# A change to a kernel

A Trainium2 kernel in raw Bass. Each change is traced through the code before it is run; then its result is given, and at the end why.

## The inputs

From the reference program:

~~~python
kernel_name = 'mk_adj_ffn_d2_adj_r2_7a8c9c'
~~~

The reference program's inputs, by name, type and shape:

~~~text
x: float32 [2048, 128]
adj: int32 [2048, 2048]
L0_gnn_W: float32 [128, 128]
L0_gnn_b: float32 [128]
L0_gnn_a: float32 [4, 64]
L0_ffn_Wg: float32 [8, 128]
L0_ffn_bg: float32 [8]
L0_ffn_W1: float32 [8, 512, 128]
L0_ffn_b1: float32 [8, 512]
L0_ffn_W2: float32 [8, 128, 512]
L0_ffn_b2: float32 [8, 128]
L1_gnn_W: float32 [128, 128]
L1_gnn_a: float32 [64, 1]
L1_ffn_route_id: int32 [64]
L1_ffn_Wi: float32 [256, 128]
L1_ffn_bi: float32 [256]
L1_ffn_Wr: float32 [2, 16, 256, 256]
L1_ffn_br: float32 [2, 16, 256]
L1_ffn_Ws: float32 [2, 1, 256, 256]
L1_ffn_bs: float32 [2, 1, 256]
L1_ffn_Wo: float32 [128, 256]
L1_ffn_bo: float32 [128]
~~~

## The kernel

This version passes the check below. Parts that the changes do not touch are left out, as marked.

~~~python
from contextlib import ExitStack
import numpy as np
import concourse.bass as bass
from concourse import mybir
ALU = mybir.AluOpType
ACT = mybir.ActivationFunctionType
F32 = mybir.dt.float32
BF16 = mybir.dt.bfloat16
I32 = mybir.dt.int32
AX_X = mybir.AxisListType.X
RMAX = bass.bass_isa.ReduceOp.max
P = 128
N = 2048
T = N // P
CT = 4
C = T // CT
CW = CT * P
H = 4
DH = P // H
V1 = DH + 1
PARTS = 3
VW = PARTS * V1
QT = 4
Q = T // QT
E0 = 8
HC = 4
E1 = 16
HID = 256
KC = HID // P
L = 2
GRP = 32
GT = P // GRP
EPS = 1e-5
SLOPE = 0.2
BIG = 2.0 ** 40
SHIFT = 60.0
LIFT = 15.0
NEG = -3.0e38
XC = P + 2 * H
XM = XC + 1
class Count:
    def __init__(self):
        self.n, self.off, self.bank = {}, {}, {}
    def event(self, name, by=1):
        self.n[name] = self.n.get(name, 0) + by
        return self.at(name)
    def at(self, name):
        return self.off.get(name, 0) + self.n.get(name, 0)
    def fill(self, b, name):
        self.event(name)
        self.bank[b] = (name, self.n[name])
    def freed(self, b):
        name, n = self.bank[b]
        return name, self.off.get(name, 0) + n
    def enter(self, i, first, per):
        self.at_entry = dict(self.n), dict(self.off), dict(self.bank)
        for name, by in per.items():
            self.off[name] = (i - first) * by + self.off.get(name, 0)
    def leave(self, turns, per):
        n0, off0, bank0 = self.at_entry
        made = {name: n - n0.get(name, 0) for name, n in self.n.items() if n != n0.get(name, 0)}
        assert made == per, (made, per)
        for b, (name, n) in self.bank.items():
            assert bank0.get(b) in ((name, n), (name, n - per.get(name, 0))), (b, name)
        for name, by in per.items():
            self.off[name] = (turns - 1) * by + off0.get(name, 0)
def gnn_moe_stack(nc, a, out):
    with ExitStack() as ctx:
        def sb(name, shape, dt=F32):
            return ctx.enter_context(nc.sbuf_tensor(name, shape, dt))
        def sem(name):
            return ctx.enter_context(nc.semaphore(name))
# ... lines 73 to 75 left out
        hTc = sb("hTc", [P, CW])
        xn = sb("xn", [P, CT, P])
        odiv = sb("odiv", [P, CT, P])
        sbc = sb("sbc", [P, H, CW])
# ... lines 80 to 94 left out
        def in_arena(parts, *dims):
            n = int(np.prod(dims))
            at[0] += n
            return arena[0:parts, at[0] - n:at[0]]
# ... lines 99 to 114 left out
        reg_c = sb("reg_c", [P, 4096])
# ... lines 116 to 133 left out
        waited = sb("waited", [P, 1])
# ... lines 135 to 175 left out
        bank = [ctx.enter_context(nc.psum_tensor(f"bank{b}", [P, 512], F32)) for b in range(8)]
        bankb = [t[:, :].bitcast(BF16) for t in bank]
        full = [sem(f"bank{b}_full") for b in range(8)]
        s_x = [sem(f"x_chunk{c}_loaded") for c in range(C)]
        s_w = sem("first_projection_loaded")
# ... lines 181 to 195 left out
        s_arg = sem("exponents_ready")
        s_exp = sem("exponentials_ready")
        s_xb = sem("bias_added_to_chunk")
        s_split = sem("gpsimd_split_step_done")
# ... lines 200 to 222 left out
        NW = 4 + 2 * H + 2
        NW2 = 6 + 2 * PARTS
        NW1 = 5
        NC = 8
        ROWS = (range(6, 8), range(8, 10), range(10, 13), range(13, T))
        HB = (2, 3, 6, 7)
        BANK3 = 2 * C + C * E0
        BANK5 = C * (E0 // 2 + 1)
        FFN_Y = C * (E0 + 1)
        block = ctx.enter_context(nc.Block())
        def more(ap, n):
            return ap.unsqueeze(len(ap.shape)).to_broadcast([*ap.shape, n])
        def split(engine, h, then):
            f = uf[:, :, h, :, :]
            for b in range(2):
                engine.tensor_tensor(uf[:, :, h, b, 0:DH], whx0[:, :, h * DH:(h + 1) * DH],
                                     more(bd[:, :, h, b], DH), ALU.mult)
            then(engine.tensor_copy(uf[:, :, h, :, DH], bd[:, :, h, :]))
            then(engine.tensor_copy(u6[:, :, h, :, 0, :], f))
            then(engine.tensor_tensor(f, f, u6[:, :, h, :, 0, :], ALU.subtract))
            then(engine.tensor_copy(u6[:, :, h, :, 1, :], f))
            if h:
                engine.wait_ge(s_u, h)
            engine.tensor_tensor(u6[:, :, h, :, 2, :], f, u6[:, :, h, :, 1, :], ALU.subtract).then_inc(s_u, 1)
        @block.sync
        def _(sp):
# ... lines 249 to 252 left out
            with nc.allow_non_contiguous_dma(reason="small vectors"):
                for h in range(H):
                    for s in range(2):
                        src = a["ga0"][h:h + 1, :] if s == 0 else a["ga1"]
                        sp.dma_start(asel[s][h * DH:(h + 1) * DH, h:2 * H:H],
                                     src.rearrange("o (k d) -> (o d) k", k=2)).then_inc(s_w, 16)
# ... lines 259 to 270 left out
            def load_pair(c, h, wait):
                if wait:
                    sp.wait_ge(full[5], c * (H + 1) + (h if h >= 2 else h - 1))
                e = slice(2 * h, 2 * h + 2)
                sp.dma_start(w1[:, h % 2, :, :], a["w1T"][:, e, :]).then_inc(s_wp[h % 2], 16)
                sp.dma_start(w2[:, h % 2, :, :, :], a["w2T"][:, e, :, :]).then_inc(s_wp[h % 2], 16)
            for h in range(H):
                load_pair(0, h, h >= 2)
            with sp.Fori(1, C) as c:
                for h in range(H):
                    load_pair(c, h, True)
            sp.wait_ge(s_acc, FFN_Y)
            sp.dma_start(wiT, a["wiT"]).then_inc(s_w1, 16)
            sp.dma_start(bi, a["bi"]).then_inc(s_w1, 16)
            sp.dma_start(ws, a["wsT"]).then_inc(s_w1, 16)
            sp.dma_start(woT, a["woT"]).then_inc(s_w1, 16)
            sp.dma_start(bo, a["bo"].to_broadcast([P, P])).then_inc(s_w1, 16)
            def select(pair, wait):
                for r in range(2):
                    for l in range(L):
                        for g in range(GT):
                            s = (r * L + l) * GT + g
                            e = sp.value_load(route[0:1, bass.ds(pair * 2 * GT + r * GT + g, 1)], min_val=0,
                                              max_val=E1 - 1)
                            if wait:
                                sp.wait_ge(full[3 + 2 * r],
                                           (pair - 1) * (L + 1) + ((BANK5 if r else BANK3) + l + 1))
                            elif (r, l, g) == (1, 0, 0):
                                sp.wait_ge(full[1], C * H + 1)
                            sp.dma_start(wsel[:, s, :, :].rearrange("p k n -> p (k n)").unsqueeze(1),
                                         a["wrT"][:, l, bass.ds(e, 1), :]).then_inc(s_sel[s], 16)
            sp.wait_ge(s_u, H + C)
            sp.wait_ge(s_exp, 2 + C)
            select(0, False)
            with sp.Fori(1, T // 2) as pair:
                select(pair, True)
        @block.gpsimd
        def _(pool):
            nc.gpsimd.memset(ident[:, :], 0.0).then_inc(s_pool, 1)
            for m in (asel[0], asel[1]):
                nc.gpsimd.memset(m[:, :], 0.0).then_inc(s_const, 1)
            nc.gpsimd.memset(ones[:, :], 1.0).then_inc(s_const, 1)
            for i, v in enumerate((SHIFT, SLOPE * SHIFT, -SHIFT, -SLOPE * SHIFT)):
                last = nc.gpsimd.memset(consts[:, i:i + 1], v)
            last.then_inc(s_const, 1)
            nc.gpsimd.iota(first_i[:, :], pattern=[[-1, E0]], base=E0, channel_multiplier=0).then_inc(s_pool, 1)
            nc.gpsimd.iota(chan_i[:, :], pattern=[[0, 1]], base=0, channel_multiplier=1).then_inc(s_pool, 1)
            pool.wait_ge(s_pool, 3)
            nc.gpsimd.affine_select(out=ident[:, :], in_=ident[:, :], compare_op=ALU.not_equal, fill=1.0,
                                    base=0, pattern=[[-1, P]], channel_multiplier=1).then_inc(s_pool, 1)
            nc.gpsimd.tensor_copy(first_w[:, :], first_i[:, :]).then_inc(s_const, 1)
            nc.gpsimd.tensor_copy(chan[:, :], chan_i[:, :]).then_inc(s_const, 1)
            pool.wait_ge(s_pool, 4)
            nc.gpsimd.tensor_copy(identb[:, :], ident[:, :]).then_inc(s_const, 1)
            nc.gpsimd.memset(ysb[:, 0:2, :], 0.0)
            nc.gpsimd.memset(pmax[:, :], 0.0).then_inc(s_const, 1)
            def load_rows(r):
                if r >= 4:
                    pool.wait_ge(full[7], r - 3 + (0 if r < 8 else 2 if r < 12 else 3))
                pool.dma_start(adj[:, r % 4, :], a["adj"][r * P:(r + 1) * P, :]).then_inc(s_adj[r % 4], 16)
            pool.wait_ge(s_w, 16 * NW)
            for r in range(8):
                load_rows(r)
            for c in range(C):
                pool.wait_ge(s_xn, c + 1)
                xi = x[:, c * CT:(c + 1) * CT, :]
                nc.gpsimd.tensor_tensor(xi, xi, brow.unsqueeze(1).to_broadcast([P, CT, P]),
                                        ALU.add).then_inc(s_xb, 1)
            pool.wait_ge(s_pm, 1)
            nc.gpsimd.partition_all_reduce(gmax[:, :], pmax[:, :], P, RMAX).then_inc(s_gm, 1)
            pool.wait_ge(s_exp, 1)
            k = Count()
            def then(ins):
                ins.then_inc(s_split, 1)
                pool.wait_ge(s_split, k.event("split"))
            for h in range(1, H):
                split(nc.gpsimd, h, then)
                for r in {1: range(8, 10), 2: range(10, 12), 3: range(12, T)}[h]:
                    load_rows(r)
            pool.wait_ge(s_w2, 16 * NW2)
            then(nc.gpsimd.tensor_tensor(brs, brs, bsr, ALU.add))
            for g in range(1, P // GRP):
                then(nc.gpsimd.tensor_scalar(above_g[:, g - 1:g], chan[:, 0:1], float(g * GRP), -1.0, ALU.is_ge,
                                             ALU.mult))
            for g in range(1, PARTS):
                then(nc.gpsimd.tensor_copy(bpart, brs))
                then(nc.gpsimd.tensor_scalar(bpart, bpart, above_g[:, g - 1:g], None, ALU.mult))
                then(nc.gpsimd.tensor_tensor(brs, brs, bpart, ALU.add))
            nc.gpsimd.tensor_copy(bparts[:, :, :].rearrange("e l n -> e (l n)"), brs).then_inc(s_wc, 1)
            then(nc.gpsimd.tensor_scalar(above_g[:, :], above_g[:, :], float(GRP), None, ALU.mult))
            for g in range(1, P // GRP):
                then(nc.gpsimd.tensor_tensor(chan[:, :], chan[:, :], above_g[:, g - 1:g], ALU.add))
            for n in range(FFN_Y):
                c, e = divmod(n, E0 + 1)
                pool.wait_ge(ev["y"], n + 1)
                if e:
                    pool.wait_ge(s_acc, n)
                xi = x[:, c * CT:(c + 1) * CT, :]
                nc.gpsimd.tensor_tensor(xi, xi, ysb[:, e % 3, :].rearrange("p (t d) -> p t d", d=P),
                                        ALU.add).then_inc(s_acc, 1)
                if c == C - 1 and e in (2, 3, 5, E0):
                    g = (2, 3, 5, E0).index(e)
                    tiles = slice(g * CT, (g + 1) * CT)
                    pool.wait_ge(s_exp, 3 + g)
                    nc.gpsimd.tensor_tensor(v1[:, tiles, 0:P], whx1[:, tiles, 0:P],
                                            v1[:, tiles, P:P + 1].to_broadcast([P, CT, P]),
                                            ALU.mult).then_inc(s_u, 1)
            nc.gpsimd.tensor_copy(routef[:, :], route16[:, :]).then_inc(s_pool, 1)
            pool.wait_ge(s_pool, 5)
            nc.gpsimd.tensor_scalar(onehot[:, :], routef[:, :], chan[:, 0:1], None,
                                    ALU.is_equal).then_inc(s_pool, 1)
            pool.wait_ge(s_w1, 16 * NW1)
            for l in range(L):
                for kc in range(KC):
                    d = ws[:, l, kc * HID + kc * P:kc * HID + (kc + 1) * P]
                    nc.gpsimd.tensor_tensor(d, d, ident[:, :], ALU.add).then_inc(s_wc, 1)
            pool.wait_ge(s_pool, 6)
            outv = out.rearrange("(t p) d -> p t d", p=P)
            for c in range(C):
                nc.gpsimd.tensor_copy(ohx.rearrange("e (g i) -> e g i", i=GRP),
                                      more(onehot[:, c * CT * GT:(c + 1) * CT * GT], GRP)).then_inc(s_ohx, 1)
                pool.wait_ge(s_xn, 3 * C + c + 1)
                xi = x[:, c * CT:(c + 1) * CT, :]
                nc.gpsimd.tensor_tensor(xi, xi, bo.unsqueeze(1).to_broadcast([P, CT, P]),
                                        ALU.add).then_inc(s_xb, 1)
                pool.wait_ge(s_xb, C + c + 1)
                for i in range(CT):
                    pool.wait_ge(ev["y"], FFN_Y + c * CT + i + 1)
                    xi = x[:, c * CT + i, :]
                    nc.gpsimd.tensor_tensor(xi, xi, ysb[:, 0, i * P:(i + 1) * P], ALU.add).then_inc(s_acc, 1)
                pool.wait_ge(s_acc, FFN_Y + c * CT + CT)
                pool.dma_start(outv[:, c * CT:(c + 1) * CT, :],
                               x[:, c * CT:(c + 1) * CT, :]).then_inc(s_out, 16)
            pool.wait_ge(s_out, 16 * C)
        @block.tensor
        def _(pe):
            k = Count()
            mm = nc.tensor.matmul
            def use(b, event):
                if b in k.bank:
                    name, v = k.freed(b)
                    pe.wait_ge(ev[name], v)
                k.fill(b, event)
            def ln_transpose(b=6, src=xn):
                pe.wait_ge(s_xn, k.event("xn"))
                use(b, "hTc")
                for i in range(CT):
                    last = nc.tensor.transpose(bank[b][:, i * P:(i + 1) * P], src[:, i, :], ident[:, :])
                last.then_inc(full[b], 1)
            def normalised():
                pe.wait_ge(ev["hTc"], k.at("hTc"))
            def mask_rows(r):
                pe.wait_ge(s_adj[r % 4], 16 * (r // 4 + 1))
                for half in range(2):
                    b = 6 + half
                    use(b, "mask")
                    for j in range(T // 2):
                        jt = half * T // 2 + j
                        last = nc.tensor.transpose(bankb[b][:, j * P:(j + 1) * P],
                                                   adj[:, r % 4, jt * P:(jt + 1) * P], identb[:, :])
                    last.then_inc(full[b], 1)
            def project(s, c):
                pe.wait_ge(ev["hTc"], s * 2 * C + c + 1)
                for i in range(CT):
                    b = 2 + i // 2
                    if i % 2 == 0:
                        use(b, "proj")
                    t = c * CT + i
                    last = mm(bank[b][:, (i % 2) * XM:(i % 2) * XM + XC + s], hT[:, t * P:(t + 1) * P],
                              wxs[s][:, 0:XC + s], start=True, stop=True)
                    if i % 2:
                        last.then_inc(full[b], 1)
            def source_row(h, c):
                b = 6 + h % 2
                use(b, "rows")
                mm(bank[b][:, :], wrep[:, h, :], hT[:, bass.ts(c, CW)], start=True,
                   stop=True).then_inc(full[b], 1)
            def attend(h):
                use(0, "att")
                use(1, "att")
                for q in range(Q):
                    pe.wait_ge(s_ind, k.event("ind"))
                    for j in range(QT):
                        t = q * QT + j
                        for i in range(CT):
                            for b in range(2):
                                o = (i % 2) * 2 * VW + b * VW
                                last = mm(bank[i // 2][:, o:o + VW], ind[:, q, b, j, i * P:(i + 1) * P],
                                          u[:, (t * H + h) * 2 + b, :, :],
                                          start=(t == 0 and i % 2 == 0 and b == 0), stop=(t == T - 1),
                                          skip_group_check=True)
                            if t == T - 1 and i % 2:
                                last.then_inc(full[i // 2], 1)
                    if q < Q - 1:
                        last.then_inc(s_indf, 1)
            def scores():
                ln_transpose()
                normalised()
                use(4, "sc")
                for i in range(CT):
                    o = bank[4][:, i * E0:(i + 1) * E0]
                    mm(o, hTc[:, i * P:(i + 1) * P], wgT[:, :], start=True, stop=False)
                    last = mm(o, ones[0:1, :], bg[:, :], start=False, stop=True)
                last.then_inc(full[4], 1)
            def combine():
                pe.wait_ge(s_comb, k.event("comb"))
                use(6, "combT")
                for i in range(CT):
                    last = nc.tensor.transpose(bank[6][0:E0, i * P:(i + 1) * P], comb[:, i, :], ident[:, :])
                last.then_inc(full[6], 1)
                pe.wait_ge(ev["combT"], k.at("combT"))
                use(5, "y")
                for i in range(CT):
                    last = mm(bank[5][:, i * P:(i + 1) * P], combT[:, i, :], b2[:, :], start=True, stop=True)
                last.then_inc(full[5], 1)
            def first_layer(pair):
                s = pair % 2
                pe.wait_ge(s_wp[s], k.event(f"pair{s}", 32))
                for e in (2 * pair, 2 * pair + 1):
                    for c in range(HC):
                        b = HB[c]
                        use(b, "hid")
                        mm(bank[b][:, :], w1[:, s, e % 2, c * P:(c + 1) * P], hTc[:, :], start=True,
                           stop=True).then_inc(full[b], 1)
            def second_layer(pair):
                s = pair % 2
                for e in (2 * pair, 2 * pair + 1):
                    b = 4 + e % 2
                    use(b, "y")
                    pe.wait_ge(ev["hid"], k.at("hid") - (HC if e % 2 == 0 else 0))
                    for i in range(CT):
                        for c in range(HC):
                            last = mm(bank[b][:, i * P:(i + 1) * P], hid[:, e % 2, c, i * P:(i + 1) * P],
                                      w2[:, s, e % 2, c, :], start=(c == 0), stop=(c == HC - 1))
                    last.then_inc(full[b], 1)
            pe.wait_ge(s_const, NC)
            for r in range(CT):
                mask_rows(r)
                if r == 1:
                    ln_transpose(6, xn)
            pe.wait_ge(s_w, 16 * NW)
            pe.wait_ge(s_brep, 1)
            use(6, "ext")
            mm(bank[6][:, 0:8], wnat[0], asel[0][:, :], start=True, stop=True)
            mm(bank[6][:, 8:16], wnat[1], asel[1][:, :], start=True, stop=True)
            mm(bank[6][:, 16:24], brep, asel[0][:, :], start=True, stop=True).then_inc(full[6], 1)
            pe.wait_ge(ev["ext"], 1)
            for c in range(1, C + 1):
                if c < C:
                    ln_transpose((6, 4)[c % 2], (xn, odiv)[c % 2])
                project(0, c - 1)
            pe.wait_ge(s_rep, H)
            for h in range(H):
                source_row(h, 0)
            pe.wait_ge(s_wsq, 1)
            use(6, "bound")
            mm(bank[6][:, 0:2 * H + 1], ones[:, :], wsq[:, :], start=True, stop=True).then_inc(full[6], 1)
            for r in range(CT, CT + 2):
                mask_rows(r)
            for h in range(H):
                pe.wait_ge(s_u, h + 1)
                attend(h)
                source_row(h, 1)
                for r in ROWS[h]:
                    mask_rows(r)
            def chunk0(next_rows):
                scores()
                first_layer(0)
                for h in range(H):
                    attend(h)
                    source_row(h, next_rows)
                    if h:
                        first_layer(h)
                    second_layer(h)
                    if h == 0:
                        combine()
            pe.wait_ge(s_w2, 16 * NW2)
            chunk0(2)
            per = {"att": 8, "ind": 16, "rows": 4, "xn": 1, "hTc": 1, "sc": 1, "comb": 1, "combT": 1,
                   "hid": 32, "y": 9, "pair0": 64, "pair1": 64}
            with pe.Fori(2, C) as c:
                k.enter(c, 2, per)
                chunk0((c + 1) % C)
                k.leave(C - 2, per)
            def attend1(t, prob=prob, ready=s_prob):
                if t == 0:
                    use(0, "att")
                    use(1, "att")
                pe.wait_ge(ready, k.event("prob0" if ready is s_prob0 else "prob"))
                for i in range(CT):
                    b, o = (0, i * (P + 1)) if i < 3 else (1, 0)
                    last = mm(bank[b][:, o:o + P + 1], prob[:, t % 8, i * P:(i + 1) * P], v1[:, t, :],
                              start=(t == 0 and i in (0, 3)), stop=(t == T - 1), skip_group_check=True)
                    if t == T - 1 and i >= 2:
                        last.then_inc(full[b], 1)
                if t % QT == QT - 1 and t < T - 1:
                    last.then_inc(s_probf, 1)
            def ready(b):
                name, v = k.freed(b)
                pe.wait_ge(ev[name], v)
            def hidden(i):
                b = 2 + i % 2 * 2
                use(b, "htt")
                for m in range(KC):
                    last = mm(bank[b][:, m * P:(m + 1) * P], wiT[:, m * P:(m + 1) * P],
                              hTc[:, i * P:(i + 1) * P], start=True, stop=True)
                last.then_inc(full[b], 1)
            def layer(i, l):
                r, b = i % 2, 3 + i % 2 * 2
                o = bank[b][:, 0:HID]
                use(b, "htt")
# ... lines 582 to 586 left out
                for g in range(GT):
                    s = (r * L + l) * GT + g
                    pe.wait_ge(s_sel[s], k.event(f"sel{r}{l}{g}", 16))
                    for kc in range(KC):
                        c = kc * P + g * GRP
                        last = mm(bank[b][g * GRP:(g + 1) * GRP, 0:HID], htt[:, r, l, c:c + GRP],
                                  wsel[:, s, kc, :], start=False, stop=(kc == KC - 1),
                                  skip_group_check=True, tile_position=(0, g * GRP))
                last.then_inc(full[b], 1)
            def turn(i):
                b = 2 + i % 2 * 2
                ready(b + 1)
                use(b, "htt")
                for kc in range(KC):
                    last = nc.tensor.transpose(bank[b][:, kc * P:(kc + 1) * P],
                                               hn[:, i % 2, kc * P:(kc + 1) * P], ident[:, :])
                last.then_inc(full[b], 1)
            def output(i):
                r, b = i % 2, 3 + i % 2 * 2
                ready(b - 1)
                use(b, "y")
                for kc in range(KC):
                    last = mm(bank[b][:, 0:P], htt[:, r, L, kc * P:(kc + 1) * P], woT[:, kc, :],
                              start=(kc == 0), stop=(kc == KC - 1))
                last.then_inc(full[b], 1)
            def prepare1(c):
                ln_transpose()
                project(1, c)
                if c == 0:
                    pe.wait_ge(s_rep, 2 * H)
                if c < 2:
                    for h in range(H):
                        source_row(h, c)
            def quad(q):
                pe.wait_ge(s_u, H + 1 + q)
                for t in range(q * QT, (q + 1) * QT):
                    attend1(t, prob0, s_prob0)
# ... lines 624 to 639 left out
            def chunk1(next_rows):
                for t in range(QT):
                    attend1(t)
                ln_transpose()
                normalised()
                pe.wait_ge(s_ohx, k.event("ohx"))
# ... lines 646 to 659 left out
            chunk1(2)
            per = {"att": 2, "prob": 16, "rows": 4, "xn": 1, "hTc": 1, "ohx": 1, "htt": 20, "y": 4}
            per.update({f"sel{r}{l}{g}": 32 for r in range(2) for l in range(L) for g in range(GT)})
            with pe.Fori(2, C) as c:
                k.enter(c, 2, per)
                chunk1((c + 1) % C)
                k.leave(C - 2, per)
            ln_transpose()
            normalised()
            pe.wait_ge(s_ohx, k.event("ohx"))
# ... lines 670 to 681 left out
        def _(act):
            k = Count()
            af = nc.scalar.activation
            def got(b):
                act.wait_ge(full[b], k.event(f"full{b}"))
            def ln_out(c=None, b=6):
                got(b)
                af(hTc[:, :] if c is None else hT[:, c * CW:(c + 1) * CW], bank[b][:, :],
                   ACT.Copy).then_inc(ev["hTc"], 1)
            def mask_rows(r):
                for half in range(2):
                    b = 6 + half
                    got(b)
                    af(maskT[:, half * 8:(half + 1) * 8, r * P:(r + 1) * P],
                       bankb[b].rearrange("p (j i) -> p j i", i=P), ACT.Copy).then_inc(ev["mask"], 1)
            def project(whx, c):
                for half in range(2):
                    b = 2 + half
                    got(b)
                    n = whx.shape[2]
                    af(whx[:, c * CT + 2 * half:c * CT + 2 * half + 2, :],
                       bank[b][:, 0:2 * XM].rearrange("p (t k) -> p t k", t=2)[:, :, 0:n],
                       ACT.Copy).then_inc(ev["proj"], 1)
            def source_row(h):
                got(6 + h % 2)
                af(sbc[:, h, :], bank[6 + h % 2][:, :], ACT.Copy).then_inc(ev["rows"], 1)
            def source_rows1(parity):
                for h in range(H):
                    got(6 + h % 2)
                    af(rows1[:, bass.ds((parity * H + h) * CW, CW)], bank[6 + h % 2][:, :], ACT.Exp,
                       bias=nmx[:, h:h + 1], scale=SLOPE).then_inc(ev["rows"], 1)
            def sums(*widths):
                v = k.event("sums") - 1
                if not (isinstance(v, int) and v <= 0):
                    act.wait_ge(s_attf, v)
                o = 0
                for b, w in enumerate(widths):
                    got(b)
                    af(att[:, o:o + w], bank[b][:, 0:w], ACT.Copy).then_inc(ev["att"], 1)
                    o += w
            def y_slot(slots):
                v = k.event("y") - slots
                if not (isinstance(v, int) and v <= 0):
                    act.wait_ge(s_acc, v)
            def scores():
                ln_out()
                got(4)
                af(sc[:, :, :], bank[4][:, 0:CT * E0].rearrange("p (t e) -> p t e", e=E0),
                   ACT.Copy).then_inc(ev["sc"], 1)
            def gate():
                act.wait_ge(s_gap, k.event("gap"))
                af(gst[:, 3, :], gst[:, 2, :], ACT.Exp).then_inc(s_gex, 1)
            def combine():
                got(6)
                af(combT[:, :, :], bank[6][0:E0, :].rearrange("p (t i) -> p t i", i=P),
                   ACT.Copy).then_inc(ev["combT"], 1)
                y_slot(3)
                got(5)
                af(ysb[:, 2, :], bank[5][:, :], ACT.Copy).then_inc(ev["y"], 1)
            def first_layer(pair):
                for e in (2 * pair, 2 * pair + 1):
                    for c in range(HC):
                        got(HB[c])
                        af(hid[:, e % 2, c, :], bank[HB[c]][:, :], ACT.Relu,
                           bias=b1[:, e, c:c + 1]).then_inc(ev["hid"], 1)
            def second_layer(e):
                if e == 0:
                    act.wait_ge(s_comb, k.event("comb"))
                y_slot(3)
                got(4 + e % 2)
                for i in range(CT):
                    last = af(ysb[:, (e if e < 2 else e + 1) % 3, i * P:(i + 1) * P],
                              bank[4 + e % 2][:, i * P:(i + 1) * P], ACT.Copy, scale=comb[:, i, e:e + 1])
                last.then_inc(ev["y"], 1)
            with nc.allow_non_contiguous_dma(reason="small vectors"):
                act.dma_start(bcol[:, :], a["gb0"].rearrange("o k -> k o")).then_inc(s_w, 16)
            for s in range(2):
                act.dma_start(wnat[s], a[f"gW{s}"]).then_inc(s_w, 16)
                act.dma_start(wxs[s][:, 0:P], a[f"gWT{s}"]).then_inc(s_w, 16)
            act.dma_start(brow, a["gb0"].to_broadcast([P, P])).then_inc(s_w, 16)
            for r in range(CT):
                mask_rows(r)
                if r == 1:
                    ln_out(0)
            got(6)
            af(wxs[0][:, P:XC], bank[6][:, 0:8], ACT.Copy)
            af(wxs[1][:, P:XC], bank[6][:, 8:16], ACT.Copy)
            af(bac[:, :], bank[6][:, 16:24], ACT.Copy).then_inc(ev["ext"], 1)
            for c in range(1, C + 1):
                if c < C:
                    ln_out(c, (6, 4)[c % 2])
                project(whx0, c - 1)
            for h in range(H):
                source_row(h)
            got(6)
            af(wnorm[:, :], bank[6][:, 0:2 * H + 1], ACT.Copy).then_inc(ev["bound"], 1)
            act.wait_ge(s_arg, 1)
            af(bd[:, :, :, 0], dsh[:, :, :], ACT.Exp, bias=consts[:, 0:1])
            af(bd[:, :, :, 1], dsh[:, :, :], ACT.Exp, bias=consts[:, 1:2], scale=SLOPE).then_inc(s_exp, 1)
            act.wait_ge(s_arg, 2)
            af(ab[:, :, :, 0], arg[:, :, :, 0], ACT.Exp, bias=consts[:, 2:3])
            af(ab[:, :, :, 1], arg[:, :, :, 1], ACT.Exp, bias=consts[:, 3:4]).then_inc(s_exp, 1)
            def above(n, h, q):
                if isinstance(n, int) and n == 0:
                    pass
                elif q < Q - 1:
                    act.wait_ge(s_indf, n * (Q - 1) + (q + 1 - (Q - 1)))
                else:
                    act.wait_ge(full[1], n)
                for j in range(QT):
                    last = af(ind[:, q, 1, j, :], sbc[:, h, :], ACT.Relu, bias=nd[:, q * QT + j, h:h + 1],
                              scale=BIG)
                last.then_inc(s_above, 1)
            def head(c, h):
                above(c * H + h + 1, (h + 1) % H, 1)
                sums(4 * VW, 4 * VW)
                source_row(h)
            for q in range(1, Q):
                above(0, 0, q)
                if q < 3:
                    mask_rows(CT + q - 1)
            act.wait_ge(s_xb, C)
            for h in range(H):
                head(0, h)
                if h == 2:
                    act.wait_ge(s_u, H)
                rows = list(ROWS[h])
                for q in (2, 3):
                    for r in rows[q - 2:q - 1]:
                        mask_rows(r)
                    above(h + 1, (h + 1) % H, q)
                for r in rows[2:]:
                    mask_rows(r)
            per = {"sums": 4, "full0": 4, "full1": 4, "full6": 12, "full7": 10, "full4": 5, "gap": 1, "comb": 1,
                   "full5": 5, "y": 9, "full2": 8, "full3": 8}
            act.wait_ge(s_w2, 16 * NW2)
            act.wait_ge(s_wc, 1)
            def chunk0(c):
                scores()
                first_layer(0)
                gate()
                for h in range(H):
                    head(c, h)
                    if h:
                        first_layer(h)
                    for e in (2 * h, 2 * h + 1):
                        above(c * H + h + 1, (h + 1) % H, 2 + e % 2)
                        second_layer(e)
                    if h == 0:
                        combine()
            chunk0(1)
            with act.Fori(2, C) as c:
                k.enter(c, 2, per)
                chunk0(c)
                k.leave(C - 2, per)
            def prepare1(c):
                tiles = slice(c * CT, (c + 1) * CT)
                ln_out(c)
                project(whx1, c)
                act.wait_ge(ev["proj"], 2 * C + 2 * (c + 1))
                act.wait_ge(s_nmx, 1)
                for h in range(H):
                    af(nd[:, tiles, h], whx1[:, tiles, P + H + h], ACT.Exp, bias=nmx[:, h:h + 1], scale=-SLOPE)
                af(v1[:, tiles, P], whx1[:, tiles, XC], ACT.Exp, bias=nmx[:, H:H + 1]).then_inc(s_exp, 1)
                if c < 2:
                    source_rows1(c)
            scores()
            for h in range(H):
                first_layer(h)
                if h == 0:
                    gate()
                elif h < 3:
                    prepare1(h)
                for e in (2 * h, 2 * h + 1):
# ... lines 856 to 861 left out
            def hidden(i):
                b = 2 + i % 2 * 2
                got(b)
                for m in range(KC):
                    last = af(htt[:, i % 2, 0, m * P:(m + 1) * P], bank[b][:, m * P:(m + 1) * P], ACT.Relu,
                              bias=bi[:, m:m + 1])
                last.then_inc(ev["htt"], 1)
            def layer(i):
                b = 3 + i % 2 * 2
                got(b)
                af(hn[:, i % 2, :], bank[b][:, 0:HID], ACT.Relu).then_inc(ev["htt"], 1)
            def turn(i, l):
                b = 2 + i % 2 * 2
                got(b)
                af(htt[:, i % 2, l + 1, :], bank[b][:, 0:HID], ACT.Copy).then_inc(ev["htt"], 1)
            def output(i):
                b = 3 + i % 2 * 2
                y_slot(CT)
                got(b)
                af(ysb[:, 0, i * P:(i + 1) * P], bank[b][:, 0:P], ACT.Copy).then_inc(ev["y"], 1)
            per = {"sums": 1, "full0": 1, "full1": 1, "full6": 3, "full7": 2, "full2": 6, "full3": 6,
                   "full4": 6, "full5": 6, "y": 4}
            with act.Fori(1, C) as c:
                k.enter(c, 1, per)
                ln_out()
                hidden(0)
                for i in range(CT):
# ... lines 889 to 899 left out
                k.leave(C - 1, per)
            ln_out()
            for i in range(0, CT, 2):
                pair = (i, i + 1)
# ... lines 904 to 913 left out
        def _(dve):
            k = Count()
            v = nc.vector
            def then(ins):
                ins.then_inc(s_dve, 1)
                dve.wait_ge(s_dve, k.event("dve"))
            def statistics(t0, at=0):
                for i in range(CT):
                    last = v.bn_stats(out=halves[:, at + i, :], in_=x[:, t0 + i, :])
                return last
            def moments_of(n):
                mean = [halves[:, 0:n, 1], halves[:, 0:n, 4]]
                v.tensor_tensor(step[:, 0:n], mean[0], mean[1], ALU.subtract)
                v.tensor_tensor(means[:, 0:n], mean[0], mean[1], ALU.add)
                then(v.tensor_tensor(var[:, 0:n], halves[:, 0:n, 2], halves[:, 0:n, 5], ALU.add))
                v.tensor_scalar(means[:, 0:n], means[:, 0:n], 0.5, None, ALU.mult)
                then(v.tensor_tensor(step[:, 0:n], step[:, 0:n], step[:, 0:n], ALU.mult))
                then(v.scalar_tensor_tensor(var[:, 0:n], step[:, 0:n], P / 4.0, var[:, 0:n], ALU.mult, ALU.add))
            def deviations(n):
                moments_of(n)
                then(v.tensor_scalar(var[:, 0:n], var[:, 0:n], 1.0 / P, EPS, ALU.mult, ALU.add))
                inverse_root(n)
            def scale(t0, to=xn, at=0):
                for i in range(CT):
                    last = v.tensor_scalar(to[:, i, :], x[:, t0 + i, :], means[:, at + i:at + i + 1],
                                           rstd[:, at + i:at + i + 1], ALU.subtract, ALU.mult)
                last.then_inc(s_xn, 1)
            def inverse_root(n):
                v.tensor_scalar(nhalf[:, 0:n], var[:, 0:n], -0.5, None, ALU.mult)
                then(v.tensor_scalar(rstd[:, 0:n].bitcast(I32), var[:, 0:n].bitcast(I32), -0.5, 1597463007.0,
                                     ALU.mult, ALU.add))
                for _ in range(3):
                    then(v.tensor_tensor(step[:, 0:n], rstd[:, 0:n], rstd[:, 0:n], ALU.mult))
                    then(v.tensor_tensor(step[:, 0:n], step[:, 0:n], nhalf[:, 0:n], ALU.mult))
                    then(v.scalar_tensor_tensor(rstd[:, 0:n], step[:, 0:n], 1.5, rstd[:, 0:n], ALU.add, ALU.mult))
            def norm(c, unit):
                dve.wait_ge(ev["hTc"], unit)
                if not isinstance(c, int):
                    v.memset(waited[:, :], 0.0)
                then(statistics(c * CT))
                deviations(CT)
                scale(c * CT)
# ... lines 956 to 960 left out
            for c in range(C):
                if c >= 2:
                    dve.wait_ge(ev["hTc"], c - 1)
                scale(c * CT, (xn, odiv)[c % 2], c * CT)
                if c == 0:
                    dve.wait_ge(s_const, NC)
                    dve.wait_ge(s_w, 16 * NW)
                    v.tensor_scalar(brep, ones[:, :], bcol[:, 0:1], None, ALU.mult).then_inc(s_brep, 1)
            dve.wait_ge(ev["ext"], 1)
            def replicate(s):
                for h in range(H):
                    v.tensor_scalar(wrep[:, h, :], ones[:, :], wxs[s][:, P + h:P + h + 1], None,
                                    ALU.mult).then_inc(s_rep, 1)
            replicate(0)
            wm = wxs[1][:, XC:XM]
            then(v.reduce_sum(wm, wxs[1][:, P + H:XC], AX_X))
            then(v.tensor_scalar(wm, wm, 1.0 / H, None, ALU.mult))
            v.tensor_tensor(wsq[:, :], wxs[1][:, P:XM], wxs[1][:, P:XM], ALU.mult).then_inc(s_wsq, 1)
            then(v.tensor_tensor(bsum[:, :], bac[:, 0:H], bac[:, H:2 * H], ALU.add))
            def indicate(c, h, quads=range(Q)):
                n = c * H + h
                cs = bass.ts(c, CW)
                for q in quads:
                    if q:
                        dve.wait_ge(s_above, n * (Q - 1) + q)
                        last = v.tensor_tensor(ind[:, q, 0, :, :], maskT[:, q * QT:(q + 1) * QT, cs],
                                               ind[:, q, 1, :, :], ALU.min)
                    else:
                        dve.wait_ge(ev["rows"], n + 1)
                        if not (isinstance(n, int) and n == 0):
                            dve.wait_ge(s_indf, (n - 1) * (Q - 1) + 1)
                        for t in range(QT):
                            last = v.scalar_tensor_tensor(ind[:, 0, 0, t, :], sbc[:, h, :], thr[:, t, h:h + 1],
                                                          maskT[:, t, cs], ALU.is_gt, ALU.mult)
                    last.then_inc(s_g, 1)
                    dve.wait_ge(s_g, n * Q + (q + 1))
                    v.tensor_tensor(ind[:, q, 1, :, :], maskT[:, q * QT:(q + 1) * QT, cs], ind[:, q, 0, :, :],
                                    ALU.subtract).then_inc(s_ind, 1)
            dve.wait_ge(ev["proj"], 2 * C)
            S0, D0 = whx0[:, :, P:P + H], whx0[:, :, P + H:P + 2 * H]
            then(v.tensor_tensor(nd[:, :, :], D0, bsum[:, :].unsqueeze(1).to_broadcast([P, T, H]), ALU.add))
            then(v.tensor_scalar(thr[:, :, :], nd[:, 0:QT, :], -1.0, None, ALU.mult))
            then(v.tensor_scalar(nd[:, :, :], nd[:, :, :], BIG, None, ALU.mult))
            v.tensor_reduce(pmax[:, :], D0.rearrange("p t h -> p h t"), AX_X, ALU.max).then_inc(s_pm, 1)
            dve.wait_ge(s_gm, 1)
            g0 = gmax[:, :].unsqueeze(1).to_broadcast([P, T, H])
            v.tensor_tensor(dsh[:, :, :], D0, g0, ALU.subtract).then_inc(s_arg, 1)
            then(v.tensor_tensor(gb[:, :], gmax[:, :], bsum[:, :], ALU.add))
            then(v.tensor_tensor(zt[:, :, :], S0, gb[:, :].unsqueeze(1).to_broadcast([P, T, H]), ALU.add))
            then(v.scalar_tensor_tensor(zm[:, :, :], zt[:, :, :], SLOPE, zt[:, :, :], ALU.mult, ALU.max))
            v.tensor_tensor(arg[:, :, :, 0], zt[:, :, :], zm[:, :, :], ALU.subtract)
            v.scalar_tensor_tensor(arg[:, :, :, 1], zt[:, :, :], SLOPE, zm[:, :, :], ALU.mult,
                                   ALU.subtract).then_inc(s_arg, 1)
            dve.wait_ge(ev["mask"], 2 * CT)
            indicate(0, 0, range(1))
            dve.wait_ge(s_exp, 1)
            split(v, 0, then)
            def merge(c, h):
                n = c * H + h
                dve.wait_ge(ev["att"], n * 2 + 2)
                a4 = att[:, :].rearrange("p (g s v) -> p g s v", s=PARTS, v=V1)
                then(v.tensor_tensor(red[:, :, :], a4[:, :, 1, :], a4[:, :, 2, :], ALU.add))
                v.tensor_tensor(red[:, :, :], red[:, :, :], a4[:, :, 0, :], ALU.add).then_inc(s_attf, 1)
                dve.wait_ge(s_attf, n + 1)
                dve.wait_ge(s_exp, 2)
                then(v.tensor_tensor(wred[:, :, :].rearrange("p (t b) v -> p t b v", b=2),
                                     red[:, :, :].rearrange("p (t b) v -> p t b v", b=2),
                                     more(ab[:, bass.ts(c, CT), h, :], V1), ALU.mult))
                w4 = wred[:, :, :].rearrange("p (t b) v -> p t b v", b=2)
                then(v.tensor_tensor(num[:, :, :], w4[:, :, 0, :], w4[:, :, 1, :], ALU.add))
                then(v.reciprocal(rden[:, :], num[:, :, DH]))
                then(v.tensor_tensor(odiv[:, :, 0:DH], num[:, :, 0:DH], more(rden[:, :], DH), ALU.mult))
                xo = x[:, bass.ts(c, CT), h * DH:(h + 1) * DH]
                then(v.tensor_tensor(xo, xo, odiv[:, :, 0:DH], ALU.add))
            def best(c, unit):
                dve.wait_ge(ev["sc"], unit - C + 1)
                fw = first_w[:, :].unsqueeze(1).to_broadcast([P, CT, E0])
                src = sc
                for r in range(2):
                    then(v.tensor_reduce(gst[:, r, :], src[:, :, :], AX_X, ALU.max))
                    then(v.tensor_tensor(key[:, :, :], src[:, :, :], more(gst[:, r, :], E0), ALU.is_equal))
                    then(v.tensor_tensor(key[:, :, :], key[:, :, :], fw, ALU.mult))
                    then(v.tensor_reduce(gst[:, 4, :], key[:, :, :], AX_X, ALU.max))
                    then(v.tensor_tensor(oh[:, r, :, :], key[:, :, :], more(gst[:, 4, :], E0), ALU.is_equal))
                    if r == 0:
                        then(v.scalar_tensor_tensor(sc2[:, :, :], oh[:, 0, :, :], NEG, sc[:, :, :], ALU.mult,
                                                    ALU.add))
                        src = sc2
                v.tensor_tensor(gst[:, 2, :], gst[:, 1, :], gst[:, 0, :], ALU.subtract).then_inc(s_gap, 1)
            def gate(c, unit):
                dve.wait_ge(s_gex, unit - C + 1)
                then(v.tensor_scalar(gst[:, 5, :], gst[:, 3, :], 1.0, None, ALU.add))
                then(v.reciprocal(gst[:, 6, :], gst[:, 5, :]))
                then(v.tensor_tensor(gst[:, 7, :], gst[:, 3, :], gst[:, 6, :], ALU.mult))
                v.tensor_tensor(key[:, :, :], oh[:, 1, :, :], more(gst[:, 7, :], E0), ALU.mult)
                then(v.tensor_tensor(sc2[:, :, :], oh[:, 0, :, :], more(gst[:, 6, :], E0), ALU.mult))
                v.tensor_tensor(comb[:, :, :], key[:, :, :], sc2[:, :, :], ALU.add).then_inc(s_comb, 1)
            for h in range(H):
                indicate(0, h, range(0 if h else 1, Q))
                if h == 1:
                    dve.wait_ge(s_xb, C)
                if h:
                    merge(0, h - 1)
            per = {"dve": 4 * 6 + 15 + 15}
            with dve.Fori(1, C) as c:
                k.enter(c, 1, per)
                merge(c - 1, H - 1)
                norm(c - 1, c - 1 + C)
                dve.wait_ge(ev["mask"], c * 2 * CT + 2 * CT)
                indicate(c, 0, range(2))
# ... lines 1071 to 1089 left out
            def norm1(c):
                dve.wait_ge(s_acc, (c + 1) * (E0 + 1))
                dve.wait_ge(ev["hTc"], 2 * C + c)
                then(statistics(c * CT))
                deviations(CT)
                scale(c * CT)
            def probabilities(c, first, quads, prob=prob, ready=s_prob):
                cs = bass.ts(c, CW)
                for q in quads:
                    if q >= 2:
                        dve.wait_ge(s_probf, c * (Q - 1) + (q - 1))
                    elif not first:
                        if q == 0:
                            dve.wait_ge(s_probf, c * (Q - 1))
                        else:
                            dve.wait_ge(full[1], c + C * H)
                    for h in range(H):
                        before = k.at("step") - QT
                        for j in range(QT):
# ... lines 1109 to 1111 left out
                            last = v.scalar_tensor_tensor(
                                prob[:, t % 8, :], rows1[:, bass.ds((c % 2 * H + h) * CW, CW)], nd[:, t, h:h + 1],
                                maskT[:, t, cs] if h == 0 else prob[:, t % 8, :], ALU.max, ALU.mult)
                            last.then_inc(s_step if h < H - 1 else ready, 1)
                        if h < H - 1:
                            k.event("step", QT)
            def merge1(c):
                dve.wait_ge(ev["att"], c * 2 + (2 * C * H + 2))
                a3 = att[:, 0:CT * (P + 1)].rearrange("p (t v) -> p t v", v=P + 1)
                then(v.reciprocal(rden[:, :], a3[:, :, P]))
                for i in range(CT):
                    xo = x[:, c * CT + i, :]
                    last = v.scalar_tensor_tensor(xo, a3[:, i, 0:P], rden[:, i:i + 1], xo, ALU.mult, ALU.add)
                last.then_inc(s_attf, 1)
                dve.wait_ge(s_attf, c + (C * H + 1))
            norm1(0)
            norm1(1)
            for q in range(Q):
                if q == 0:
                    dve.wait_ge(ev["rows"], H * (C + 2))
                if q == Q - 1:
                    dve.wait_ge(ev["rows"], H * (C + 3))
                    probabilities(1, True, range(1))
                dve.wait_ge(s_exp, 3 + q)
                probabilities(0, True, range(q, q + 1), prob0, s_prob0)
                if q in (0, 2):
                    norm1(2 + q // 2)
            per = {"dve": 1 + 15, "step": T * (H - 1)}
            def rest(c):
                merge1(c - 1)
                norm(c - 1, c - 1 + 3 * C)
                probabilities(c, False, range(1, Q))
# ... lines 1144 to 1152 left out
def kernel(**inputs):
# ... lines 1154 to 1174 left out
    for name, v in lay.items():
        v = np.ascontiguousarray(v)
        arrays[f"in_{name}"] = v
        args[name] = nc.dram_tensor(f"in_{name}", v.shape, mybir.dt.from_np(v.dtype), kind="ExternalInput").ap()
    out = nc.dram_tensor("out_x", (N, P), F32, kind="ExternalOutput").ap()
# ... lines 1180 to 1183 left out
~~~

## The check

Each version is built for the chip and then run in the instruction-level simulator with its race detector on. The run must end, and the outputs must be finite and agree with the reference within bounds. A version can fail by a data race, a semaphore race, a deadlock, NaN or inf, wrong values, a read of memory that it has not written, or a refusal by the build. The simulator fills memory that was never written with NaN and refuses most reads of bytes that still belong to an earlier tile.

## Change 1, to the kernel above

~~~diff
--- before.py
+++ after.py
@@ -326,10 +326,10 @@
             nc.gpsimd.memset(pmax[:, :], 0.0).then_inc(s_const, 1)
             def load_rows(r):
                 if r >= 4:
-                    pool.wait_ge(full[7], r - 3 + (0 if r < 8 else 2 if r < 12 else 3))
+                    pool.wait_ge(full[7], r - 3 + (2 if r < 12 else 3))
                 pool.dma_start(adj[:, r % 4, :], a["adj"][r * P:(r + 1) * P, :]).then_inc(s_adj[r % 4], 16)
             pool.wait_ge(s_w, 16 * NW)
-            for r in range(8):
+            for r in range(4):
                 load_rows(r)
             for c in range(C):
                 pool.wait_ge(s_xn, c + 1)
@@ -338,6 +338,8 @@
                                         ALU.add).then_inc(s_xb, 1)
             pool.wait_ge(s_pm, 1)
             nc.gpsimd.partition_all_reduce(gmax[:, :], pmax[:, :], P, RMAX).then_inc(s_gm, 1)
+            for r in range(4, 8):
+                load_rows(r)
             pool.wait_ge(s_exp, 1)
             k = Count()
             def then(ins):
@@ -504,10 +506,7 @@
                                       w2[:, s, e % 2, c, :], start=(c == 0), stop=(c == HC - 1))
                     last.then_inc(full[b], 1)
             pe.wait_ge(s_const, NC)
-            for r in range(CT):
-                mask_rows(r)
-                if r == 1:
-                    ln_transpose(6, xn)
+            ln_transpose(6, xn)
             pe.wait_ge(s_w, 16 * NW)
             pe.wait_ge(s_brep, 1)
             use(6, "ext")
@@ -525,6 +524,8 @@
             pe.wait_ge(s_wsq, 1)
             use(6, "bound")
             mm(bank[6][:, 0:2 * H + 1], ones[:, :], wsq[:, :], start=True, stop=True).then_inc(full[6], 1)
+            for r in range(CT):
+                mask_rows(r)
             for r in range(CT, CT + 2):
                 mask_rows(r)
             for h in range(H):
@@ -759,10 +760,7 @@
                 act.dma_start(wnat[s], a[f"gW{s}"]).then_inc(s_w, 16)
                 act.dma_start(wxs[s][:, 0:P], a[f"gWT{s}"]).then_inc(s_w, 16)
             act.dma_start(brow, a["gb0"].to_broadcast([P, P])).then_inc(s_w, 16)
-            for r in range(CT):
-                mask_rows(r)
-                if r == 1:
-                    ln_out(0)
+            ln_out(0)
             got(6)
             af(wxs[0][:, P:XC], bank[6][:, 0:8], ACT.Copy)
             af(wxs[1][:, P:XC], bank[6][:, 8:16], ACT.Copy)
@@ -798,8 +796,8 @@
                 source_row(h)
             for q in range(1, Q):
                 above(0, 0, q)
-                if q < 3:
-                    mask_rows(CT + q - 1)
+                for r in range(2 * q - 2, 2 * q):
+                    mask_rows(r)
             act.wait_ge(s_xb, C)
             for h in range(H):
                 head(0, h)
@@ -1011,10 +1009,10 @@
             v.tensor_tensor(arg[:, :, :, 0], zt[:, :, :], zm[:, :, :], ALU.subtract)
             v.scalar_tensor_tensor(arg[:, :, :, 1], zt[:, :, :], SLOPE, zm[:, :, :], ALU.mult,
                                    ALU.subtract).then_inc(s_arg, 1)
+            dve.wait_ge(s_exp, 1)
+            split(v, 0, then)
             dve.wait_ge(ev["mask"], 2 * CT)
             indicate(0, 0, range(1))
-            dve.wait_ge(s_exp, 1)
-            split(v, 0, then)
             def merge(c, h):
                 n = c * H + h
                 dve.wait_ge(ev["att"], n * 2 + 2)
~~~

### Trace

1. Hunks in order.
 - Pool `load_rows`: the full[7] threshold for r = 4..7 goes from r-3 to r-1.
 - Pool: only rows 0..3 load first; rows 4..7 load after `partition_all_reduce` (adj slots 0..3, s_adj).
 - PE: `mask_rows(0..3)` leaves the start (`ln_transpose(6, xn)` stays) and comes after "bound" (banks 6, 7).
 - ACT: the same removal; `ln_out(0)` stays.
 - ACT: the q loop evacuates rows 2q-2 and 2q-1, so rows 0..5 for q = 1..3.
 - DVE: `s_exp` wait and `split(v, 0, then)` move ahead of the ev["mask"] wait and `indicate(0, 0, range(1))`.

2. Threshold on full[7]. Does it match the new fill order? Bank 7 fills now: `source_row(1,0)`=1, `source_row(3,0)`=2, rows 0..3 = 3..6, rows 4,5 = 7,8. Head 0: rows 6,7 = 9,10. Head 1: source row 11, rows 8,9 = 12,13. Head 2: rows 10,11,12 = 14,15,16. Head 3: source row 17, rows 13..15 = 18..20. `load_rows(4)` needs row 0 read: 4-3+2 = 3, equal. r=7: 6, row 3. r=8: 7, row 4. r=11: 10, row 7. r=12: 12-3+3 = 12, row 8. r=15: 15, row 11 = 15. Each value is exact. Only PE fills raise full[7], and the Trainium skill's TensorE page says matmuls complete in program order, so the half-1 increment also covers the half-0 reads of adj.

3. s_adj. PE waits `16 * (r // 4 + 1)`: 16 for rows 0..3, 32 for rows 4..7. Row 4's DMA into slot 0 is issued only after full[7] >= 3, and PE had already seen s_adj[0] >= 16. No two DMAs share an in-flight slot semaphore, so partial increments of one cannot stand in for another.

4. PE bank 6 and 7 reuse. First `ln_transpose(6, xn)`: bank 6 is absent from k.bank, no wait, nothing earlier in it. `use(6, "ext")` waits ev hTc >= 1. c=1 uses bank 4, c=2 uses bank 6 after ext, c=3 uses bank 4 after hTc. `use(6, "bound")` waits for the rows event of `source_row(2)`, 3. Then `mask_rows(0)`: bank 6 waits ev bound 1, bank 7 waits ev rows 4. Row 1 waits mask 1 and 2. The bank state at the end of the prologue is that of row 15 either way, so the `leave` assertions over banks see the same names and counts.

5. ACT against PE order. Bank 6 on PE: hTc, ext, hTc(c=2), source rows 0 and 2, bound, rows 0..5. ACT: `ln_out(0)`, `got(6)` ext, `ln_out(2)`, source rows, wnorm, then mask rows 0,1 (q=1), 2,3 (q=2), 4,5 (q=3). Equal, so each `k.event("full6")` number names the right fill. Bank 7: rows 1 and 3, then masks, equal. After that come `ROWS` 6,7 in head 0. No mask row is skipped or doubled: `range(2 * q - 2, 2 * q)` gives 0-1, 2-3, 4-5.

6. Can the early phase lock? DVE `scale(0)` gives s_xn 1 before anything else, then s_brep after s_const 8 (asel 2, ones, consts, first_w, chan, identb, pmax = 8) and s_w. PE transposes chunk 0, ACT raises hTc 1, ext follows. DVE at c=2 waits hTc 1 and at c=3 hTc 2; PE's c=1 transpose needs only s_xn 2. Projections end with ev proj 8, and DVE computes pmax, s_pm. None of this needs a mask row now. Pool's adds wait s_xn 1..4, then `s_pm`, all satisfied; s_gm 1 is raised before `load_rows(4)`.

7. Can the middle phase lock? ACT needs bound (PE, after s_wsq, which DVE issues before its proj wait), then s_arg 1 and 2. DVE gives s_arg after s_gm, and both arg steps precede its new `dve.wait_ge(s_exp, 1)`. ACT raises s_exp 1 after s_arg 1: no cycle. `above(0, 0, 1)` takes the n == 0 branch with no wait, then rows 0,1 are evacuated; those adj rows were loaded at the start. Pool's `load_rows(7)` waits full[7] >= 6, row 3, which PE reaches once ACT has emptied row 2 at q=2. ACT gets there with no further help from Pool. Rows 4,5 at q=3 need loads 4,5, which need full[7] 3 and 4. Closed.

8. Does Pool, blocked in loads 4..7, hold back anything needed? It delays split 1, whose partner wait is s_u >= 1 from DVE's split 0; that needs only s_exp 1. PE's `attend(0)` wants s_u 1 and s_ind 1..4: DVE waits mask 8 (rows 0..3, reached at q=2), then s_above 1..3, made by q=1..3. ACT's `s_xb` >= 4 was raised by Pool before the all-reduce. Loads 8,9 want full[7] 7,8 (rows 4,5, before attend). Load 10 wants 9 (row 6), which follows `attend(0)`, ACT `head(0,0)` and load 6, already issued. No cycle.

9. DVE reorder. Does split 0 lose an ordering the mask wait gave? It reads whx0 (ev proj 8 waited above) and bd (s_exp 1, raised by the second bd activation; the Trainium skill calls ScalarE strict FIFO). It writes uf and u6 for h=0, and PE first reads u6 after s_u 1. Pool's splits of h >= 1 touch the neighbouring slices of the same tensors under the same s_exp 1 gate. `then` supplies the same-engine waits, and the total of "dve" events before the Fori is unchanged.

10. indicate(0,0,q=0) reads maskT chunk 0 after ev mask 8; rows are still evacuated 0..3 first, so 8 still means chunk 0. The later wait `c * 2 * CT + 2 * CT` = 16 for c=1 still means rows 4..7. It reads thr (ordered by `then`) and sbc (ev rows 1).

11. Data types and operands: all moved instructions keep theirs; no new tensor, no space growth. Bank 6 holds fp32 before bf16 transposes; each reader touches only columns its own fill wrote, and later matmuls begin with start=True.

12. The arena layout and SP lines 259 to 270 are left out; an alias or an absolute wait there is not visible. ev["mask"] values keep their row order, but full[6] and full[7] values in the prologue shift.

13. Weighing: the renumbered full[7] waits, the matching bank order and the dependency chain all close. The riskiest access is row 4's DMA into adj slot 0, closed by `pool.wait_ge(full[7], r - 3 + (2 if r < 12 else 3))` = 3. The forecast is a pass, with residual doubt over the unseen lines.

Verdict before the run: it passes the check (chance of passing: 90 in 100).

### Result

The version passed the check. It also gave the right result on a Trainium2 chip.

## Why change 1 passed

A near version failed with a data race:

~~~text
RaceCondition: Single-core race (core 0)
WRITE(reg_c) without proper synchronization with prior op WRITE(reg_c) that updates adj_slot0_loaded to 16, but this WRITE only waited on adj_slot0_loaded >= 0. Both are SDMA packets (numbered per (queue, engine) ring, over the whole run, in the order their producers registered them): prior is packets on SWDGE queue 0 (qPoolDynamic) engines 0,1,2,3,4,5,6,7,8,9,10,11,12,13,14,15 (#0 on engine 0); current is packets on SWDGE queue 0 (qPoolDynamic) engines 0,1,2,3,4,5,6,7,8,9,10,11,12,13,14,15 (#4 on engine 0): same ring (engine 0), but no packet from #0 up to (not including) #4 carries DMB or WB [cut]
[cut]
~~~

From that version to this one:

~~~diff
--- before.py
+++ after.py
@@ -327,8 +327,8 @@
             def load_rows(r):
                 if r >= 4:
-                    pool.wait_ge(full[7], r - 3 + (0 if r < 8 else 2 if r < 12 else 3))
+                    pool.wait_ge(full[7], r - 3 + (2 if r < 12 else 3))
                 pool.dma_start(adj[:, r % 4, :], a["adj"][r * P:(r + 1) * P, :]).then_inc(s_adj[r % 4], 16)
             pool.wait_ge(s_w, 16 * NW)
-            for r in range(8):
+            for r in range(4):
                 load_rows(r)
             for c in range(C):
@@ -339,4 +339,6 @@
             pool.wait_ge(s_pm, 1)
             nc.gpsimd.partition_all_reduce(gmax[:, :], pmax[:, :], P, RMAX).then_inc(s_gm, 1)
+            for r in range(4, 8):
+                load_rows(r)
             pool.wait_ge(s_exp, 1)
             k = Count()
~~~

The easiest place to break is the reuse of the four `adj` slots. `source_row(1, 0)` and `source_row(3, 0)` now fill bank 7 before any mask row, so full[7] stands at 2 first and rows 0 to 3 raise it to 3, 4, 5, 6. `r - 3 + (2 if r < 12 else 3)` asks 3 for row 4 and 6 for row 7, which are the fills of rows 0 and 3.

The near version kept `0 if r < 8`. Row 4 then waited for full[7] >= 1, which `source_row(1, 0)` meets without any wait on `s_adj[0]`. Its DMA could overwrite slot 0 while row 0 was landing or before it was transposed. The message names this: two writes to `reg_c`, the later having waited only on `adj_slot0_loaded >= 0`, both on the Pool queue. That `adj` lies in `reg_c` is likely, since its declaration is left out. The Trainium skill's DMA page says the same queue does not order two DMAs.

The place of the loads matters too. With the new threshold, `load_rows(5)` ahead of the all-reduce would need row 1. PE fills that only after ACT empties row 0, which follows `act.wait_ge(s_arg, 1)` and so `s_gm`: a cycle (not run). Loading rows 4 to 7 after `partition_all_reduce` avoids it.

The deciding rule comes from the code's counts and the skill page, and the message agrees.

The trace in hindsight. The forecast was right. Step 2 decided it: its full[7] count (the two source rows at 1 and 2, rows 0 to 3 at 3 to 6, row 8 at 12, row 11 at 15) recounts correctly. Step 3 adds the `s_adj` wait that the near version's message found missing, and steps 6 to 8 close the cycles. Step 12 named the left-out arena layout and SP lines as open. The pass settles that no fault arose there under the check, and the chip gave the right result.

To carry over. When a change moves the consumers of a reused buffer behind other fills of the PSUM bank whose semaphore guards the reuse, recount every threshold from the new fill order. Then check that the producer's new wait does not sit ahead of work its own consumers need.
